# A change to a kernel

A Trainium2 kernel in raw Bass. Each change is traced through the code before it is run; then its result is given, and at the end why.

## The inputs

From the reference program:

~~~python
kernel_name = 'mk_macaron_d2_jaxref_r4_bed7a2'
~~~

The reference program's inputs, by name, type and shape:

~~~text
L0_attn_x: float32 [1, 4096, 256]
L0_attn_Wq: float32 [256, 256]
L0_attn_Wk: float32 [256, 256]
L0_attn_Wv: float32 [256, 256]
L0_attn_Wo: float32 [256, 256]
L0_attn_fmq_w: float32 [32, 32]
L0_attn_fmq_b: float32 [32]
L0_attn_fmk_w: float32 [32, 32]
L0_attn_fmk_b: float32 [32]
L0_attn_rms_w: float32 [32]
L0_ffn_router_w: float32 [8, 256]
L0_ffn_router_b: float32 [8]
L0_ffn_w_up: float32 [8, 512, 256]
L0_ffn_w_down: float32 [8, 256, 512]
L0_ffn_shared_w_up: float32 [1, 512, 256]
L0_ffn_shared_w_down: float32 [1, 256, 512]
L1_attn_Wqvk: float32 [256, 768]
L1_attn_Wo: float32 [256, 256]
L1_ffn_W_fc: float32 [1024, 256]
L1_ffn_W_proj: float32 [256, 1024]
~~~

## The kernel

This version passes the check below. Parts that the changes do not touch are left out, as marked.

~~~python
from contextlib import ExitStack
import concourse.bass as bass
from concourse import mybir
P = 128
D = 256
DC = D // P
EPS = 1e-5
F32 = mybir.dt.float32
F32R = mybir.dt.float32r
BF16 = mybir.dt.bfloat16
U32 = mybir.dt.uint32
ALU = mybir.AluOpType
ACT = mybir.ActivationFunctionType
AX_X = mybir.AxisListType.X
class Scope:
# ... lines 16 to 18 left out
        ctx.callback(self.release)
    def release(self):
        if self.sems:
            self.nc.clear_and_free_semaphores(self.sems)
            self.nc.all_engine_barrier()
    def sb(self, name, shape, dt=F32):
        return self.ctx.enter_context(self.nc.sbuf_tensor(f"{self.stage}_{name}", shape, dt))
    def ps(self, name, shape, dt=F32):
        return self.ctx.enter_context(self.nc.psum_tensor(f"{self.stage}_{name}", shape, dt))
# ... lines 28 to 35 stand in the diff
        raw=s.sb("ln_raw", [P, T, 6]), tmp=s.sb("ln_tmp", [P, 4, T]), mean=s.sb("ln_mean", [P, T]),
        var=s.sb("ln_var", [P, T]), std=s.sb("ln_std", [P, T]), rstd=s.sb("ln_rstd", [P, T]),
        raw_done=s.sem("ln_raw_done"), step=s.sem("ln_step"), var_done=s.sem("ln_var_done"),
        std_done=s.sem("ln_std_done"), rstd_done=s.sem("ln_rstd_done"))
def dve_stats(dve, x, T, ln, arrived=None):
    if arrived:
        share = T // len(arrived)
        for t in range(T):
            if t % share == 0:
# ... lines 45 to 55 left out
    dve.tensor_tensor(mean_diff, raw[:, :, 1], raw[:, :, 4], ALU.subtract).then_inc(step, 1)
    dve.tensor_tensor(dev_sum, raw[:, :, 2], raw[:, :, 5], ALU.add).then_inc(step, 1)
    dve.wait_ge(step, 3)
    dve.tensor_scalar(ln["mean"][:, :], mean_sum, 0.5, None, ALU.mult).then_inc(step, 1)
    dve.scalar_tensor_tensor(out=diff_sq, in0=mean_diff, scalar=0.25, in1=mean_diff,
                             op0=ALU.mult, op1=ALU.mult).then_inc(step, 1)
    dve.wait_ge(step, 5)
    dve.scalar_tensor_tensor(out=ln["var"][:, :], in0=dev_sum, scalar=1.0 / D, in1=diff_sq,
                             op0=ALU.mult, op1=ALU.add).then_inc(ln["var_done"], 1)
# ... lines 65 to 70 left out
def dve_normalise(dve, out, x, ln, t):
    return dve.tensor_scalar(out, x[:, t, :], ln["mean"][:, bass.ds(t, 1)], ln["rstd"][:, bass.ds(t, 1)],
                             ALU.subtract, ALU.mult)
def load_x(sp, core, x_dram, x_in, const_dram, const_in):
    T = core["T"]
# ... lines 76 to 82 left out
def stage_route(nc, core, stage, x1, x2, xn, route, router, weights, load=None):
    T, x = core["T"], core["x"]
    RING = 4
    G = T // RING
    E = router["E"]
    with ExitStack() as ctx:
        s = Scope(nc, ctx, stage)
        ln = stats_buffers(s, T)
        tr = [s.ps(f"tr{k}", [P, DC, P]) for k in range(RING)]
        xn_ready, tr_done = s.sem("xn_ready"), s.sem("tr_done")
        x1_done, x2_done = s.sem("x1_done"), s.sem("x2_done")
        rw = s.sb("rw", [P, DC, E])
        rb = s.sb("rb", [P, E])
        rw1, rw2 = s.sb("rw1", [P, DC, E], F32R), s.sb("rw2", [P, DC, E], F32R)
        lgT = s.sb("lgT", [E, RING * P])
        lg = s.sb("lg", [P, T, E])
        top = s.sb("top", [P, T, 8])
        top_at = s.sb("top_at", [P, T, 8], U32)
        at_f = s.sb("at_f", [P, T, 2])
        gap = s.sb("gap", [P, T])
        ex = s.sb("ex", [P, T])
        den = s.sb("den", [P, T])
        half = s.sb("half", [P, T])
        pick = s.sb("pick", [P, 2, T, E])
        mine = s.sb("mine", [P, T, E])
        before = s.sb("before", [P, P])
        ones = s.sb("ones", [P, P])
# ... lines 110 to 117 stand in the diff
        blank = s.sb("blank", [P, BLOCK * D // P]) if load else None
        blanked = s.sem("blanked")
        lgTp = s.ps("lgTp", [E, RING * P])
        lgp = s.ps("lgp", [P, T, E])
        rank = s.ps("rank", [P, 2, T, E])
        rw_in, rw_split, router_done = s.sem("rw_in"), s.sem("rw_split"), s.sem("router_done")
        lgT_done, turned = s.sem("lgT_done"), s.sem("turned")
        lg_done, top_done, at_done = s.sem("lg_done"), s.sem("top_done"), s.sem("at_done")
        gap_done, ex_done, wstep = s.sem("gap_done"), s.sem("ex_done"), s.sem("wstep")
        before_in, cleared, picked, mine_done, ranked, sstep = (s.sem(n) for n in (
            "before_in", "cleared", "picked", "mine_done", "ranked", "sstep"))
# ... lines 129 to 133 left out
        def _(sp):
# ... lines 135 to 139 left out
            for n, (dst, src, _, _) in enumerate(weights):
                sp.dma_start(dst[:, :], src).then_inc(weights_in[n], 16)
            if load:
                sp.wait_ge(cleared, 6)
                for j in range(BLOCKS):
                    sp.dma_start(route["slots_x"][j * BLOCK:(j + 1) * BLOCK, :].rearrange("(p r) d -> p (r d)", p=P),
                                 blank[:, :]).then_inc(blanked, 16)
                sp.wait_ge(blanked, 16 * BLOCKS)
        @block.gpsimd
        def _(pool):
            for k in range(2):
                pool.memset(run[k][:, 0:T, :], 0.0).then_inc(cleared, 1)
                pool.memset(ends[k][:, 0:E], 0.0).then_inc(cleared, 1)
# ... lines 153 to 155 left out
            for n, (raw, _, part1, part2) in enumerate(weights):
# ... lines 157 to 159 left out
                pool.tensor_tensor(part2[:, :], raw[:, :], part1[:, :].bitcast(F32), ALU.subtract)
        @block.vector
        def _(dve):
# ... lines 163 to 165 left out
            for t in range(RING):
                dve_normalise(dve, xn[:, t, :], x, ln, t).then_inc(xn_ready, 1)
# ... lines 168 to 170 left out
            dve.tensor_tensor(rw2[:, :, :], rw[:, :, :], rw1[:, :, :].bitcast(F32), ALU.subtract).then_inc(rw_split, 1)
            for t in range(T):
                dve.wait_ge(x1_done, t + 1)
                dve.tensor_tensor(x2[:, :, t * P:(t + 1) * P], tr[t % RING][:, :, :],
                                  x1[:, :, t * P:(t + 1) * P].bitcast(F32), ALU.subtract).then_inc(x2_done, 1)
                if t + RING < T:
                    dve_normalise(dve, xn[:, t + RING, :], x, ln, t + RING).then_inc(xn_ready, 1)
            dve.wait_ge(turned, G)
            dve.tensor_tensor(lg[:, :, :], lgp[:, :, :], rb[:, :].unsqueeze(1).broadcast_to([P, T, E]),
# ... lines 180 to 186 left out
            dve.tensor_tensor(gap[:, :], top[:, :, 1], top[:, :, 0], ALU.subtract).then_inc(gap_done, 1)
# ... lines 188 to 190 left out
            iota = core["iota"]
            for k in range(2):
                dve.tensor_tensor(pick[:, k, :, :], iota[:, 0:E].unsqueeze(1).broadcast_to([P, T, E]),
                                  at_f[:, :, k:k + 1].broadcast_to([P, T, E]), ALU.is_equal).then_inc(picked, 1)
# ... lines 195 to 201 left out
            dve.tensor_scalar(route["share"][:, 0, :], half[:, :], 0.5, None, ALU.mult).then_inc(wstep, 1)
            dve.wait_ge(wstep, 4)
            dve.tensor_tensor(route["share"][:, 1, :], ex[:, :], route["share"][:, 0, :], ALU.mult).then_inc(wstep, 1)
            dve.wait_ge(ranked, 1)
            dve.wait_ge(cleared, 5)
            dve.tensor_copy(run[0][:, T:2 * T, :], rank[:, 1, :, :]).then_inc(sstep, 1)
            n, shift = 1, 1
            while shift < T:
                a, b = run[(n - 1) % 2], run[n % 2]
                dve.wait_ge(sstep, n)
                dve.tensor_tensor(b[:, T:2 * T, :], a[:, T:2 * T, :], a[:, T - shift:2 * T - shift, :], ALU.add).then_inc(sstep, 1)
                n, shift = n + 1, shift * 2
# ... lines 214 to 225 stand in the diff
            for k, shift in enumerate((1, 2, 4)):
                a, b = ends[k % 2], ends[(k + 1) % 2]
                dve.wait_ge(sstep, n)
                dve.tensor_tensor(b[:, E:2 * E], a[:, E:2 * E], a[:, E - shift:2 * E - shift], ALU.add).then_inc(sstep, 1)
                n += 1
            dve.wait_ge(sstep, n)
            dve.tensor_scalar(base[:, :], ends[1][:, E - 1:2 * E - 1], float(BLOCK), None, ALU.mult).then_inc(sstep, 1)
            dve.tensor_tensor(passed[:, :, :], iota[:, 0:BLOCKS].unsqueeze(2).broadcast_to([P, BLOCKS, E]),
                              ends[1][:, E:2 * E].unsqueeze(1).broadcast_to([P, BLOCKS, E]), ALU.is_ge).then_inc(sstep, 1)
            dve.wait_ge(sstep, n + 2)
            dve.tensor_tensor(at_slot[:, :, :], at_slot[:, :, :], base[:, :].unsqueeze(1).broadcast_to([P, T, E]),
                              ALU.add).then_inc(sstep, 1)
            dve.tensor_reduce(expert[:, 0, :], passed[:, :, :], AX_X, ALU.add).then_inc(sstep, 1)
            dve.wait_ge(sstep, n + 4)
            for k in range(2):
                dve.tensor_tensor(pick[:, k, :, :], pick[:, k, :, :], at_slot[:, :, :], ALU.mult).then_inc(sstep, 1)
            dve.tensor_scalar(expert[:, 1, :], expert[:, 0, :], float(E - 1), None, ALU.min).then_inc(sstep, 1)
            dve.wait_ge(sstep, n + 7)
            for k in range(2):
                dve.tensor_reduce(slot[:, k, :], pick[:, k, :, :], AX_X, ALU.add).then_inc(sstep, 1)
            dve.tensor_copy(route["expert"][:, :], expert[:, 1, :]).then_inc(sstep, 1)
            dve.wait_ge(sstep, n + 10)
            dve.tensor_copy(route["slot"][:, :, :], slot[:, :, :]).then_inc(sstep, 1)
        @block.scalar
        def _(act):
            if load:
                act.wait_ge(const_in, 16 * len(CONSTANTS))
            act_std(act, ln, core["cols"][:, 0:1])
            def logits_out(n):
                act.wait_ge(router_done, n + 1)
                wait_if(act, turned, n)
                act.activation(lgT[:, :], lgTp[:, :], ACT.Copy).then_inc(lgT_done, 1)
            for t in range(T):
                act.wait_ge(tr_done, t + 1)
                act.activation(x1[:, :, t * P:(t + 1) * P], tr[t % RING][:, :, :], ACT.Copy).then_inc(x1_done, 1)
# ... lines 261 to 266 left out
        def _(pe):
            def transposes(t):
                pe.wait_ge(xn_ready, t + 1)
                for c in range(DC):
                    mm = pe.transpose(tr[t % RING][:, c, :], xn[:, t, c * P:(c + 1) * P], core["ident"][:, :])
# ... lines 272 to 279 left out
            def turn(n):
                for j in range(RING):
                    mm = pe.matmul(lgp[:, n * RING + j, :], lgT[:, j * P:(j + 1) * P], core["ident"][0:E, 0:E], start=True, stop=True)
# ... lines 283 to 299 left out
            pe.wait_ge(before_in, 16)
            pe.wait_ge(cleared, 5)
            pe.wait_ge(mine_done, 1)
            for k, w in enumerate((before, ones)):
                mm = pe.matmul(rank[:, k, :, :].rearrange("p t e -> p (t e)"), w[:, :],
                               mine[:, :, :].rearrange("p t e -> p (t e)"), start=True, stop=True)
            mm.then_inc(ranked, 1)
def stage_experts(nc, core, stage, x1, x2, xn, route, first_up, first_dn, up_dram, dn_dram, NE, gather):
# ... lines 308 to 326 stand in the diff
        yp = [s.ps(f"yp{u}", [P, 2, D]) for u in range(2)]
        tr = [s.ps(f"tr{c}", [P, N]) for c in range(DC)]
        scattered, up_in, dn_in = s.sem("scattered"), s.sem("up_in"), s.sem("dn_in")
        xr_in, stored = [s.sem(f"xr_in{k}") for k in range(2)], [s.sem(f"stored{k}") for k in range(2)]
        y_got = [s.sem(f"y_got{k}") for k in range(RING)]
        up1_done, up_split, dn1_done, dn_split = (s.sem(n) for n in ("up1_done", "up_split", "dn1_done", "dn_split"))
        hp_ready, act_done, h_split, yp_ready = (s.sem(n) for n in ("hp_ready", "act_done", "h_split", "yp_ready"))
        y_taken, tr_done, xb1_done, xb2_done = (s.sem(n) for n in ("y_taken", "tr_done", "xb1_done", "xb2_done"))
        half_added, added = s.sem("half_added"), s.sem("added")
        block = ctx.enter_context(nc.Block())
        @block.sync
        def _(sp):
# ... lines 339 to 351 stand in the diff
                sp.dma_start(raw_up[:, :], up_dram[bass.ds(e, 1), :, :].rearrange("e p n -> (e p) n")).then_inc(up_in, 16)
                if j >= 2:
                    store(j - 2)
                if j:
                    sp.wait_ge(dn_split, j)
                sp.dma_start(raw_dn[:, :], dn_dram[bass.ds(e, 1), :, :].rearrange("e p n -> (e p) n")).then_inc(dn_in, 16)
            store(BLOCKS - 2)
            store(BLOCKS - 1)
            if not gather:
                for k in range(2):
                    sp.wait_ge(stored[k], 16 * ((BLOCKS + 1 - k) // 2))
        @block.gpsimd
        def _(pool):
            for t in range(T):
                for k in range(2):
                    at = bass.IndirectOffsetOnAxis(ap=route["slot"][:, k, t:t + 1], axis=0)
                    pool.indirect_dma_start(slots_x[:, :], at, xn[:, t, :], None).then_inc(scattered, 16)
            for j in range(BLOCKS):
                n = G + j
                pool.wait_ge(up_in, 16 * (j + 1))
                pool.wait_ge(hp_ready, n * FT)
                pool.tensor_copy(up1[:, :], raw_up[:, :]).then_inc(up1_done, 1)
                pool.wait_ge(up1_done, j + 1)
                pool.tensor_tensor(up2[:, :], raw_up[:, :], up1[:, :].bitcast(F32), ALU.subtract).then_inc(up_split, 1)
                pool.wait_ge(dn_in, 16 * (j + 1))
                pool.wait_ge(yp_ready, n * 2)
                pool.tensor_copy(dn1[:, :], raw_dn[:, :]).then_inc(dn1_done, 1)
                pool.wait_ge(dn1_done, j + 1)
                pool.tensor_tensor(dn2[:, :], raw_dn[:, :], dn1[:, :].bitcast(F32), ALU.subtract).then_inc(dn_split, 1)
            if gather:
                for k in range(2):
                    pool.wait_ge(stored[k], 16 * ((BLOCKS + 1 - k) // 2))
            for t in range(T if gather else 0):
                if t >= RING:
                    pool.wait_ge(added, t - RING + 1)
                for k in range(2):
                    at = bass.IndirectOffsetOnAxis(ap=route["slot"][:, k, t:t + 1], axis=0)
# ... lines 389 to 402 stand in the diff
            def down(t, f):
                for k, (a, b) in enumerate(((h1, dn1), (h1, dn2), (h2, dn1))):
# ... lines 405 to 411 stand in the diff
                        if f == 0 and not first:
# ... lines 413 to 487 stand in the diff
                        tile = x[:, g * TT + 2 * u + i, :]
                        mm = dve.scalar_tensor_tensor(out=tile, in0=yp[u][:, i, :], scalar=0.5, in1=tile,
                                                      op0=ALU.mult, op1=ALU.add)
# ... lines 491 to 497 stand in the diff
                y = y_in[t % RING]
                dve.wait_ge(y_got[t % RING], 32 * (t // RING + 1))
                dve.scalar_tensor_tensor(out=y[:, 0, :], in0=y[:, 0, :], scalar=route["share"][:, 0, t:t + 1], in1=x[:, t, :],
                                         op0=ALU.mult, op1=ALU.add).then_inc(half_added, 1)
                dve.wait_ge(half_added, t + 1)
                dve.scalar_tensor_tensor(out=x[:, t, :], in0=y[:, 1, :], scalar=route["share"][:, 1, t:t + 1], in1=y[:, 0, :],
                                         op0=ALU.mult, op1=ALU.add).then_inc(added, 1)
def stats_of(dve, x, lo, hi, ln, part):
# ... lines 506 to 512 left out
    dve.tensor_tensor(mean_diff, raw[:, at, 1], raw[:, at, 4], ALU.subtract).then_inc(step, 1)
    dve.tensor_tensor(dev_sum, raw[:, at, 2], raw[:, at, 5], ALU.add).then_inc(step, 1)
    dve.wait_ge(step, part * 5 + 3)
    dve.tensor_scalar(ln["mean"][:, at], mean_sum, 0.5, None, ALU.mult).then_inc(step, 1)
    dve.scalar_tensor_tensor(out=diff_sq, in0=mean_diff, scalar=0.25, in1=mean_diff,
                             op0=ALU.mult, op1=ALU.mult).then_inc(step, 1)
    dve.wait_ge(step, part * 5 + 5)
    dve.scalar_tensor_tensor(out=ln["var"][:, at], in0=dev_sum, scalar=1.0 / D, in1=diff_sq,
                             op0=ALU.mult, op1=ALU.add).then_inc(ln["var_done"], 1)
# ... lines 522 to 527 left out
def stage_spikes(nc, core, stage, x1, x2, fc, pj, out_dram=None):
    T, x = core["T"], core["x"]
    STEPS, BETA, THRESHOLD = 5, 0.9, 1.0
    F = fc[0].shape[1] // DC
    FT = F // P
    HT, UT = 4, 3
    TT = 4
    N = TT * P
    groups = [(t, TT) for t in range(0, T - TT, TT)] + [(T - TT, TT // 2), (T - TT // 2, TT // 2)]
    G = len(groups)
# ... lines 538 to 540 left out
    with ExitStack() as ctx:
        s = Scope(nc, ctx, stage)
        ln = stats_buffers(s, T)
        xn = s.sb("xn", [P, TT, D])
        r = s.sb("r", [P, 2, N])
        h = s.sb("h", [P, HT, N])
        h1, h2 = s.sb("h1", [P, HT, N], F32R), s.sb("h2", [P, HT, N], F32R)
        y, mem, leak, spk = (s.sb(n, [P, TT, D]) for n in ("y", "mem", "leak", "spk"))
        hp = [s.ps(f"hp{f}", [P, N]) for f in range(UT)]
        trp = s.ps("trp", [P, N])
        yp = [s.ps(f"yp{k}", [P, TT, D]) for k in range(2)]
# ... lines 552 to 554 left out
        hp_ready, relu_done, act_done, h_split = (s.sem(n) for n in ("hp_ready", "relu_done", "act_done", "h_split"))
# ... lines 556 to 558 left out
        for (raw, src, first, second), c in ((fc, DC), (pj, 1)):
            for half in range(2):
                halves.append(tuple(w.rearrange("p (c n) -> p c n", c=c)[:, :, half * (DC * F // c // 2):(half + 1) * (DC * F // c // 2)]
                                    for w in (raw[:, :], src, first[:, :], second[:, :])))
        def turned(t):
            return [trp, *hp][t][:, 0:DC * P] if t < TT else trp[:, 0:DC * P]
        @block.sync
        def _(sp):
            for n, (raw, src, _, _) in enumerate(halves):
                sp.dma_start(raw, src).then_inc(weights_in[n], 16)
            if out_dram is not None:
                ov = out_dram.rearrange("(t p) d -> p t d", p=P)
                for g, (at, tiles) in enumerate(groups):
                    sp.wait_ge(neuron, g * L + L)
                    sp.dma_start(ov[:, at:at + tiles, :], x[:, at:at + tiles, :]).then_inc(stored, 16)
                sp.wait_ge(stored, 16 * G)
        @block.tensor
        def _(pe):
            def transposes(t):
# ... lines 578 to 580 left out
                for c in range(DC):
                    mm = pe.transpose(turned(t)[:, c * P:(c + 1) * P], xn[:, t % TT, c * P:(c + 1) * P], core["ident"][:, :])
                mm.then_inc(tr_done, 1)
            def up(g, f):
                n = g * FT + f
                tile, tiles = groups[g]
                cols = slice(tile * P, (tile + tiles) * P)
                if f == 0:
                    pe.wait_ge(x2_done, tile + tiles)
                if g == 0 and f % HT == 0:
                    pe.wait_ge(cast_done, f // HT + 1)
                if n >= UT:
                    pe.wait_ge(act_done, n + 1 - UT)
                k = 0
                for w, v in ((fc[2], x1), (fc[2], x2), (fc[3], x1)):
                    if k == 4 and g == 0 and f % HT == 0:
                        pe.wait_ge(split_done, f // HT + 1)
                    for c in range(DC):
                        at = c * F + f * P
                        mm = pe.matmul(hp[n % UT][:, 0:tiles * P], w[:, at:at + P], v[:, c, cols], start=(k == 0), stop=(k == 5))
                        k += 1
                mm.then_inc(hp_ready, 1)
            def down(g, f):
                n = g * FT + f
                if g == 0 and f % HT == 0:
                    pe.wait_ge(split_done, f // HT + 3)
                if f == 0 and g >= 2:
                    pe.wait_ge(neuron, (g - 2) * L + Y_READ)
                pe.wait_ge(h_split, n + 1)
                for t in range(groups[g][1]):
                    for k, (a, b) in enumerate(((h1, pj[2]), (h1, pj[3]), (h2, pj[2]))):
                        mm = pe.matmul(yp[g % 2][:, t, :], a[:, f % HT, t * P:(t + 1) * P], b[:, f * D:(f + 1) * D],
                                       start=(f == 0 and k == 0 and t % 2 == 0), stop=(f == FT - 1 and k == 2),
                                       skip_group_check=True)
                mm.then_inc(h_used, 1)
# ... lines 616 to 619 left out
            for g in range(G):
                for f in range(FT):
# ... lines 622 to 624 left out
                    elif 2 <= f < FT - 2:
# ... lines 626 to 628 left out
                    elif f >= FT - 2 and g + 1 < G:
                        up(g + 1, f - FT + 2)
                    down(g, f)
        @block.scalar
        def _(act):
            def cast(n):
                act.wait_ge(weights_in[n], 16)
                raw, _, first, _ = halves[n]
                act.activation(first, raw, ACT.Copy).then_inc(cast_done, 1)
            def turned_out(t):
                act.wait_ge(tr_done, t + 1)
                act.activation(x1[:, :, t * P:(t + 1) * P], turned(t).rearrange("p (c n) -> p c n", c=DC), ACT.Copy).then_inc(x1_done, 1)
            def squares(g, f):
                n = g * FT + f
                cols = groups[g][1] * P
                act.wait_ge(hp_ready, n + 1)
                if n >= 2:
                    act.wait_ge(act_done, n - 1)
                act.activation(r[:, n % 2, 0:cols], hp[n % UT][:, 0:cols], ACT.Relu).then_inc(relu_done, 1)
                act.wait_ge(relu_done, n + 1)
                if n >= HT:
                    act.wait_ge(h_split, n + 1 - HT)
                act.activation(h[:, n % HT, 0:cols], r[:, n % 2, 0:cols], ACT.Square)
                if n >= HT:
                    act.wait_ge(h_used, n + 1 - HT)
                act.activation(h1[:, n % HT, 0:cols], r[:, n % 2, 0:cols], ACT.Square).then_inc(act_done, 1)
            def copy_y(g):
                act.wait_ge(h_used, (g + 1) * FT)
                if g:
                    act.wait_ge(neuron, (g - 1) * L + 3)
                tiles = groups[g][1]
                act.activation(y[:, 0:tiles, :], yp[g % 2][:, 0:tiles, :], ACT.Copy).then_inc(y_ready, 1)
            std_of(act, *PARTS[0], ln, 0, core["cols"][:, 0:1])
# ... lines 662 to 664 left out
            std_of(act, *PARTS[1], ln, 1, core["cols"][:, 0:1])
# ... lines 666 to 669 left out
            for g in range(G):
                for f in range(FT):
                    if f == 0:
# ... lines 673 to 676 left out
                        if g == 0:
                            std_of(act, *PARTS[2], ln, 2, core["cols"][:, 0:1])
                    elif 2 <= f < FT - 2:
# ... lines 680 to 682 left out
                    elif f >= FT - 2 and g + 1 < G:
                        squares(g + 1, f - FT + 2)
            copy_y(G - 1)
        @block.gpsimd
        def _(pool):
            for n, (raw, _, first, second) in enumerate(halves):
                pool.wait_ge(cast_done, n + 1)
                pool.tensor_tensor(second, raw, first.bitcast(F32), ALU.subtract).then_inc(split_done, 1)
            for n in range(G * FT):
                pool.wait_ge(act_done, n + 1)
                if n >= HT:
                    pool.wait_ge(h_used, n + 1 - HT)
                cols = groups[n // FT][1] * P
                pool.tensor_tensor(h2[:, n % HT, 0:cols], h[:, n % HT, 0:cols], h1[:, n % HT, 0:cols].bitcast(F32),
                                   ALU.subtract).then_inc(h_split, 1)
        @block.vector
        def _(dve):
            def rest(t):
                dve.wait_ge(x1_done, t + 1)
                at = slice(t * P, (t + 1) * P)
                dve.tensor_tensor(x2[:, :, at], turned(t).rearrange("p (c n) -> p c n", c=DC), x1[:, :, at].bitcast(F32),
                                  ALU.subtract).then_inc(x2_done, 1)
            def normalise(t):
                if t < T:
                    dve_normalise(dve, xn[:, t % TT, :], x, ln, t).then_inc(xn_ready, 1)
            def part(tile, g):
                return tile[:, 0:groups[g][1], :]
            def first(g):
                dve.wait_ge(y_ready, g + 1)
                return dve.tensor_scalar(part(spk, g), part(y, g), THRESHOLD, None, ALU.is_gt)
            def decay(k):
                return lambda g: dve.scalar_tensor_tensor(out=part(leak, g), in0=part(mem if k > 1 else y, g), scalar=BETA,
                                                          in1=part(yp[g % 2], g), op0=ALU.mult, op1=ALU.add)
            def reset(k):
                return lambda g: dve.scalar_tensor_tensor(out=part(mem, g), in0=part(mem if k > 1 else y, g),
                                                          scalar=THRESHOLD, in1=part(leak, g), op0=ALU.is_gt,
                                                          op1=ALU.subtract, reverse1=True)
            def count(k):
                return lambda g: dve.scalar_tensor_tensor(out=part(spk, g), in0=part(mem, g), scalar=THRESHOLD,
                                                          in1=part(spk, g), op0=ALU.is_gt, op1=ALU.add)
            def add_to_x(g):
                at, tiles = groups[g]
# ... lines 725 to 762 left out
def stage_linear_attention(nc, core, stage, ins, slots_y, slot, share):
    T, x = core["T"], core["x"]
# ... lines 765 to 767 left out
    with ExitStack() as ctx:
        s = Scope(nc, ctx, stage)
        RING, PART, AHEAD = 8, 4, 6
# ... lines 771 to 784 left out
        xn, xT = s.sb("xn", [P, 2, D]), s.sb("xT", [P, 2, DC, P])
# ... lines 786 to 789 left out
        o, sq, on, oT = s.sb("o", [P, 2, D]), s.sb("sq", [P, 2, D]), s.sb("on", [P, 2, D]), s.sb("oT", [P, DC, P])
# ... lines 791 to 799 left out
        oTp, yp = bank4[:, 0:D].rearrange("p (c q) -> p c q", c=DC), bank4[:, D:2 * D]
# ... lines 801 to 816 left out
        def _(sp):
            for dst, src in ((w_nat[0], ins["lwq"]), (w_nat[1], ins["lwk"]), (wv, ins["lwv"]), (wo_raw, ins["lwo"])):
                sp.dma_start(dst[:, :, :], src.rearrange("p (c n) -> p c n", c=DC)).then_inc(w_in, 16)
            for dst, src in ((b_raw[0], ins["lbq"]), (b_raw[1], ins["lbk"]), (rms, ins["lrms"]), (keep, ins["keep_kq"])):
                sp.dma_start(dst[:, :], src).then_inc(w_in, 16)
            sp.wait_ge(zeroed, 2)
            for n, src in enumerate((ins["lfq"], ins["lfk"])):
                for j in range(4):
                    sp.dma_start(blocks[n][32 * j:32 * j + 32, 32 * j:32 * j + 32], src).then_inc(fm_in, 16)
# ... lines 826 to 828 left out
        def _(pool):
            pool.memset(half_neg[:, :], -0.5).then_inc(half_set, 1)
            pool.wait_ge(half_set, 1)
            def gather(t):
                if t >= RING:
                    pool.wait_ge(added, t - RING + 1)
                for k in range(2):
                    at = bass.IndirectOffsetOnAxis(ap=slot[:, k, t:t + 1], axis=0)
                    pool.indirect_dma_start(y_in[t % RING][:, k, :], None, slots_y[:, :], at).then_inc(y_got[t % RING], 16)
# ... lines 838 to 853 left out
        def _(pe):
# ... lines 855 to 930 left out
            def step(t, k, has_next, _):
# ... lines 932 to 936 left out
                first = isinstance(t, int) and t == 0
# ... lines 938 to 950 left out
        def _(act):
            for n, src in enumerate((qp, kp)):
                act.wait_ge(wf_ready, n + 1)
                act.activation(w_feat[n][:, :, :, 0, :], src[:, :, :].rearrange("p (c j) (h e) -> p c (j h) e", c=DC, e=32),
                               ACT.Copy).then_inc(wf_done, 1)
                act.activation(w_feat[n][:, :, :, 1, :], src[:, :, :].rearrange("p (c j) (h e) -> p c (j h) e", c=DC, e=32),
                               ACT.Copy, scale=-1.0).then_inc(wf_done, 1)
            act.wait_ge(prep, 3)
            def front(t, k):
                act.wait_ge(m["tr_done"], t + 1)
                wait_if(act, m["v_ready"], t - 1)
                act.activation(xT[:, k, :, :], trp, ACT.Copy).then_inc(m["xT_done"], 1)
# ... lines 963 to 967 left out
            def k_rows(t, k):
                act.wait_ge(m["kt_ready"], t + 1)
                act.activation(kt[:, k, :, :], ktp[:, :, :], ACT.Copy).then_inc(m["kt_done"], 1)
            def o_out(t, k):
                act.wait_ge(m["o_ready"], t + 1)
                wait_if(act, m["on_done"], t - 1)
                act.activation(o[:, k, :], op[:, :], ACT.Copy, scale=SCALE).then_inc(m["o_done"], 1)
# ... lines 975 to 985 left out
        def _(dve):
# ... lines 987 to 989 left out
            dve.sem_inc(m["S_done"], 1)
            def add_rows(t):
                y = y_in[t % RING]
                dve.wait_ge(y_got[t % RING], 32 * (t // RING + 1))
                dve.scalar_tensor_tensor(out=y[:, 0, :], in0=y[:, 0, :], scalar=share[:, 0, t:t + 1], in1=x[:, t, :],
                                         op0=ALU.mult, op1=ALU.add).then_inc(half_added, 1)
                dve.wait_ge(half_added, t + 1)
                dve.scalar_tensor_tensor(out=x[:, t, :], in0=y[:, 1, :], scalar=share[:, 1, t:t + 1], in1=y[:, 0, :],
                                         op0=ALU.mult, op1=ALU.add).then_inc(added, 1)
# ... lines 999 to 1002 left out
            def part_var(q):
# ... lines 1004 to 1007 left out
                dve.tensor_tensor(mean_diff, raw[:, at, 1], raw[:, at, 4], ALU.subtract).then_inc(ln_step, 1)
                dve.tensor_tensor(dev_sum, raw[:, at, 2], raw[:, at, 5], ALU.add).then_inc(ln_step, 1)
                dve.wait_ge(ln_step, 6 * q + 3)
                dve.tensor_scalar(ln["mean"][:, at], mean_sum, 0.5, None, ALU.mult).then_inc(ln_step, 1)
                dve.scalar_tensor_tensor(out=diff_sq, in0=mean_diff, scalar=0.25, in1=mean_diff,
                                         op0=ALU.mult, op1=ALU.mult).then_inc(ln_step, 1)
                dve.tensor_scalar(dev_sum, dev_sum, 1.0 / D, EPS, ALU.mult, ALU.add).then_inc(ln_step, 1)
                dve.wait_ge(ln_step, 6 * q + 6)
                dve.tensor_tensor(var[:, at], dev_sum, diff_sq, ALU.add).then_inc(var_done, 1)
            def normalise(t):
                dve.wait_ge(rstd_done, t // PART + 1)
                dve_normalise(dve, xn[:, t % 2, :], x, ln, t).then_inc(m["xn_ready"], 1)
# ... lines 1020 to 1025 left out
            for n in range(2):
                dve.tensor_tensor(b_col[n][:, :], b_raw[n][:, :], core["cols"][:, 1:2], ALU.mult).then_inc(prep, 1)
            dve.tensor_scalar(wo[:, :, :], wo_raw[:, :, :], rms[:, 0:1], None, ALU.mult).then_inc(prep, 1)
# ... lines 1029 to 1033 left out
            def mask(t, k):
                wait_if(dve, m["o_ready"], t - 1)
                for half in range(2):
                    dve.wait_ge(m["a_ready"], t * 2 + half + 1)
                    dve.tensor_tensor(am[:, k, 4 * half:4 * half + 4, :], ap[half][:, :, :],
                                      keep[:, :].unsqueeze(1).broadcast_to([P, 4, P]), ALU.mult).then_inc(m["masked"], 1)
# ... lines 1040 to 1043 left out
            def add_y(t):
                dve.wait_ge(m["y_ready"], t + 1)
                dve.tensor_tensor(x[:, t, :], yp, x[:, t, :], ALU.add).then_inc(m["x_done"], 1)
# ... lines 1047 to 1052 left out
            def norm_a(t, k):
# ... lines 1054 to 1056 left out
                dve.tensor_scalar(ms[:, k, :], ss[:, k, :], 1.0 / DV, EPS, ALU.mult, ALU.add).then_inc(m["ms_done"], 1)
            def norm_b(t, k):
                dve.wait_ge(m["rs_done"], t + 1)
                dve.tensor_tensor(on[:, k, :].rearrange("p (h e) -> p h e", e=DV),
                                  o[:, k, :].rearrange("p (h e) -> p h e", e=DV),
                                  rs[:, k, :].unsqueeze(2).broadcast_to([P, H, DV]), ALU.mult).then_inc(m["on_done"], 1)
            v_out(0, 0)
            def step(t, k, has_next, has_two):
                first = isinstance(t, int) and t == 0
# ... lines 1066 to 1083 left out
def stage_softmax_attention(nc, core, stage, ins):
    T = core["T"]
    Tok = T * P
    H, HD = 16, 16
    qk_parts = nc.dram_tensor(f"{stage}_qk_parts", (2, 2, H * HD, Tok), F32, kind="Internal").ap()
# ... lines 1089 to 1097 left out
def softmax_project(nc, core, stage, ins, qk_parts, v, H, HD):
    T, x = core["T"], core["x"]
    TT = 4
    G = T // TT
    N = TT * P
    with ExitStack() as ctx:
# ... lines 1104 to 1106 left out
        xn, xT = s.sb("xn", [P, 2, D]), s.sb("xT", [P, 2, DC, N])
        parts = [s.sb(f"parts{j}", [P, 2, N], F32R) for j in range(4)]
# ... lines 1109 to 1124 left out
        def _(sp):
            sp.dma_start(w[:, :, :], ins["swqvk"].rearrange("p (c n) -> p c n", c=DC)).then_inc(w_in, 16)
            with sp.Fori(0, G) as g:
                for j in range(4):
                    sp.wait_ge(m["part2"], g * 4 + (j + 1))
                    dst = qk_parts[j // 2, :, (j % 2) * P:(j % 2 + 1) * P, bass.ts(g, N)]
                    sp.dma_start(dst.rearrange("a p n -> p a n"), parts[j][:, :, :].bitcast(F32)).then_inc(stored[j], 16)
# ... lines 1132 to 1164 left out
        def _(act):
            act_std(act, ln, core["cols"][:, 0:1])
            def xT_out(t, k, gk, j):
                act.wait_ge(m["tr_done"], t + 1)
                act.activation(xT[:, gk, :, j * P:(j + 1) * P], trp[k][:, :, :], ACT.Copy).then_inc(m["xT_done"], 1)
            for t in range(TT):
                xT_out(t, t % 2, 0, t)
            def step(g, k, position):
                if position != "last":
                    wait_if(act, m["v_ready"], g * TT)
                for j in range(4):
# ... lines 1176 to 1178 left out
                    act.activation(parts[j][:, 0, :], qp[j][:, :], ACT.Copy).then_inc(m["part1"], 1)
# ... lines 1180 to 1183 left out
        def _(dve):
            dve_stats(dve, x, T, ln)
            def normalise(t, k):
                wait_if(dve, m["tr_done"], t - 1)
                dve_normalise(dve, xn[:, k, :], x, ln, t).then_inc(m["xn_ready"], 1)
            for t in range(TT):
                normalise(t, t % 2)
            def step(g, k, position):
                if position != "last":
                    normalise(g * TT + TT, 0)
                for j in range(4):
                    n = g * 4 + j
                    dve.wait_ge(m["part1"], n + 1)
                    dve.tensor_tensor(parts[j][:, 1, :], qp[j][:, :], parts[j][:, 0, :].bitcast(F32),
                                      ALU.subtract).then_inc(m["part2"], 1)
# ... lines 1199 to 1205 left out
def heads_plan(G, TG, LAG, LEAD):
    steps = [(g, kt) for g in range(G) for kt in range(TG * (g + 1))]
    NS, N = len(steps), TG * P
    tiles = [(t, c) for t in range(TG * G) for c in range(t // TG + 1)]
# ... lines 1210 to 1224 left out
    for period in range(4):
        at, done, n = [[] for _ in steps], 0, 0
        for i, (g, kt) in enumerate(steps):
            cols = columns(g, kt)
# ... lines 1229 to 1265 left out
def softmax_heads(nc, core, stage, ins, qk_parts, v, o_all, H, HD):
    T = core["T"]
    Tok = T * P
    PAIRS = H // 2
    TG = 4
    G = T // TG
    N = TG * P
# ... lines 1273 to 1275 left out
    P_RING, ST_RING, A_RING, LAG = 4, 3, 2, 2
    HN = N // 2
    steps, first, at, ends = heads_plan(G, TG, LAG, 10 * TG)
# ... lines 1279 to 1305 left out
    NB0, NB = ring(False, True)[1], ring(True, True)[1]
# ... lines 1307 to 1315 left out
    with ExitStack() as ctx:
# ... lines 1317 to 1355 left out
        def _(sp):
            for n, name in enumerate(("hide_qk2", "ident2")):
                sp.dma_start(mask_raw[:, n, :, :], ins[name]).then_inc(mask_in, 16)
            def load(pair, k, piece):
                cols = slice(piece * N, (piece + 1) * N)
                for h in range(2):
                    rows = bass.ds((pair * 2 + h) * HD, HD)
                    b = 64 * h
                    for n, part in enumerate((0, 0, 1)):
                        sp.dma_start(qs[k][b + n * HD:b + (n + 1) * HD, cols].bitcast(F32), qk_parts[0, part, rows, cols]).then_inc(qk_in[k], 16)
                    src = qk_parts[1, 0:2, rows, cols]
                    sp.dma_start(ks[k][b:b + 2 * HD, cols].bitcast(F32), src).then_inc(qk_in[k], 16)
                    sp.dma_start(ks[k][b + 2 * HD:b + 3 * HD, cols].bitcast(F32), qk_parts[1, 0, rows, cols]).then_inc(qk_in[k], 16)
# ... lines 1369 to 1392 left out
        def _(pool):
# ... lines 1394 to 1403 left out
            def take_v(pair, k):
                if not (isinstance(pair, int) and pair < 2):
                    pool.wait_ge(m["pv_done"], pair * NS - NS)
                pool.tensor_tensor(vh[k][:, :, :, 0:HD], v[:, :, bass.ds(pair * 2, 2), :],
                                   zero[:, :].unsqueeze(2).unsqueeze(3).broadcast_to([P, T, 2, HD]), ALU.add).then_inc(m["vh_ready"], 1)
            def maxima_parts(pair, g):
# ... lines 1410 to 1413 left out
                pool.tensor_tensor(neg_parts[k][:, :, 0, :], neg[k][:, :, :],
                                   zero[:, :].unsqueeze(2).broadcast_to([P, 2, TG]), ALU.add).then_inc(m["part1_done"], 1)
                pool.wait_ge(m["part1_done"], n + 1)
                pool.tensor_tensor(neg_parts[k][:, :, 1, :], neg[k][:, :, :], neg_parts[k][:, :, 0, :].bitcast(F32),
                                   ALU.subtract).then_inc(m["parts_done"], 1)
            def normalise(pair, g, place):
# ... lines 1420 to 1423 left out
                pool.tensor_tensor(o_all[:, g * TG:(g + 1) * TG, bass.ds(pair * 2, 2), :], og[k][:, :, :, 0:HD],
                                   rden[k][:, :, :, :].broadcast_to([P, TG, 2, HD]), ALU.mult).then_inc(m["norm_done"], 1)
            def hide(pair, i, lo):
                pool.wait_ge(m["exp_done"], pair * (2 * NS) + 2 * i + 5)
                pool.sem_inc(m["exp_seen"], 1)
# ... lines 1429 to 1431 left out
            pool.sem_inc(m["parts_done"], 2)
            pool.sem_inc(m["norm_done"], 2)
# ... lines 1434 to 1560 left out
        def _(act):
            act.wait_ge(mask_in, 32)
            for n, dst in enumerate((hide_qk, ident)):
                act.activation(dst[:, :, :], mask_raw[:, n, :, :], ACT.Copy).then_inc(const_done, 1)
# ... lines 1565 to 1603 left out
        def _(dve):
# ... lines 1605 to 1619 left out
            def take_out(pair, g, place, slot, count):
                n = pair * G + g
                src = ap[slot][:, 0, 0:2 * P].rearrange("p (j h q e) -> p j h q e", j=2, h=2, q=2)
# ... lines 1623 to 1645 left out
def softmax_output(nc, core, stage, ins, o_all, H, HD):
    T, x = core["T"], core["x"]
    with ExitStack() as ctx:
# ... lines 1649 to 1652 left out
        yp = [s.ps(f"yp{k}", [P, D]) for k in range(4)]
# ... lines 1654 to 1690 left out
def build(nc, ins, out_dram):
    Tok = ins["x"].shape[0]
    T = Tok // P
    with ExitStack() as ctx:
        s = Scope(nc, ctx, "core")
        NE = ins["up"].shape[0]
        core = dict(T=T, x=s.sb("x", [P, T, D]), ident=s.sb("ident", [P, P]), cols=s.sb("cols", [P, 4]),
                    iota=s.sb("iota", [P, 32]))
        slot, share = s.sb("slot", [P, 2, T], U32), s.sb("share", [P, 2, T])
        slots_x, slots_y = (nc.dram_tensor(n, (BLOCKS * BLOCK, D), F32, kind="Internal").ap() for n in ("slots_x", "slots_y"))
        for n, kind in enumerate(STAGES):
            if kind in ("moe", "spike"):
                with ExitStack() as parts:
# ... lines 1704 to 1706 left out
                    first, second = (ins["up"][NE - 1], ins["dn"][NE - 1]) if kind == "moe" else (ins["fc"], ins["proj"])
# ... lines 1708 to 1712 left out
                    if kind == "moe":
                        xn = sp.sb("xn", [P, T, D])
# ... lines 1715 to 1727 left out
def kernel(**inputs):
# ... lines 1729 to 1742 left out
    cols = np.zeros((P, 4), np.float32)
# ... lines 1744 to 1779 left out
    for name, v in arrays.items():
        ins[name] = nc.dram_tensor(f"in_{name}", v.shape, mybir.dt.from_np(v.dtype), kind="ExternalInput").ap()
# ... lines 1782 to 1785 left out
~~~

## The check

Each version is built for the chip and then run in the instruction-level simulator with its race detector on. The run must end, and the outputs must be finite and agree with the reference within bounds. A version can fail by a data race, a semaphore race, a deadlock, NaN or inf, wrong values, a read of memory that it has not written, or a refusal by the build. The simulator fills memory that was never written with NaN and refuses most reads of bytes that still belong to an earlier tile.

## Change 1, to the kernel above

~~~diff
--- before.py
+++ after.py
@@ -28,8 +28,8 @@
     def sem(self, name):
         self.sems.append(self.nc.alloc_semaphore(name=f"{self.stage}_{name}"))
         return self.sems[-1]
-BLOCK = 512
-BLOCKS = 23
+BLOCK = 384
+BLOCKS = 29
 CONSTANTS = ("ident", "cols", "iota")
 def stats_buffers(s, T):
     return dict(
@@ -110,8 +110,9 @@
         run = [s.sb(f"run{k}", [P, 2 * T, E]) for k in range(2)]
         at_slot = s.sb("at_slot", [P, T, E])
         slot = s.sb("slot", [P, 2, T])
-        many = s.sb("many", [P, E, E])
-        fills, base = s.sb("fills", [P, E]), s.sb("base", [P, E])
+        MOST = (T * P + BLOCK - 1) // BLOCK
+        many = s.sb("many", [P, E, MOST])
+        fills, base = s.sb("fills", [P, MOST]), s.sb("base", [P, E])
         ends = [s.sb(f"ends{k}", [P, 2 * E]) for k in range(2)]
         passed = s.sb("passed", [P, BLOCKS, E])
         expert = s.sb("expert", [P, 2, BLOCKS])
@@ -214,12 +215,12 @@
             total = run[(n - 1) % 2]
             dve.wait_ge(sstep, n)
             dve.tensor_tensor(at_slot[:, :, :], rank[:, 0, :, :], total[:, T - 1:2 * T - 1, :], ALU.add).then_inc(sstep, 1)
-            dve.tensor_scalar(fills[:, :], iota[:, 0:E], float(BLOCK), None, ALU.mult).then_inc(sstep, 1)
+            dve.tensor_scalar(fills[:, :], iota[:, 0:MOST], float(BLOCK), None, ALU.mult).then_inc(sstep, 1)
             n += 2
             held = total[:, 2 * T - 1, :]
             dve.wait_ge(sstep, n)
-            dve.tensor_tensor(many[:, :, :], held.unsqueeze(2).broadcast_to([P, E, E]),
-                              fills[:, :].unsqueeze(1).broadcast_to([P, E, E]), ALU.is_gt).then_inc(sstep, 1)
+            dve.tensor_tensor(many[:, :, :], held.unsqueeze(2).broadcast_to([P, E, MOST]),
+                              fills[:, :].unsqueeze(1).broadcast_to([P, E, MOST]), ALU.is_gt).then_inc(sstep, 1)
             dve.wait_ge(sstep, n + 1)
             dve.tensor_reduce(ends[0][:, E:2 * E], many[:, :, :], AX_X, ALU.add).then_inc(sstep, 1)
             n += 2
@@ -308,19 +309,19 @@
     T, x = core["T"], core["x"]
     F = up_dram.shape[2] // DC
     FT = F // P
-    TT = BLOCK // P
+    TT, TB = 4, BLOCK // P
     G = T // TT
-    N = BLOCK
+    N, NB = TT * P, BLOCK
     slots_x, slots_y = route["slots_x"], route["slots_y"]
     with ExitStack() as ctx:
         s = Scope(nc, ctx, stage)
         (raw_up, _, up1, up2), (raw_dn, _, dn1, dn2) = first_up, first_dn
         h = s.sb("h", [P, FT, N])
         h1, h2 = s.sb("h1", [P, FT, N], F32R), s.sb("h2", [P, FT, N], F32R)
-        xr = [s.sb(f"xr{k}", [P, TT, D]) for k in range(2)]
-        xb1 = [s.sb(f"xb1{k}", [P, DC, N], F32R) for k in range(2)]
-        xb2 = [s.sb(f"xb2{k}", [P, DC, N], F32R) for k in range(2)]
-        y_out = [xn[:, k * TT:(k + 1) * TT, :] for k in range(2)]
+        xr = [s.sb(f"xr{k}", [P, TB, D]) for k in range(2)]
+        xb1 = [s.sb(f"xb1{k}", [P, DC, NB], F32R) for k in range(2)]
+        xb2 = [s.sb(f"xb2{k}", [P, DC, NB], F32R) for k in range(2)]
+        y_out = [xn[:, k * TB:(k + 1) * TB, :] for k in range(2)]
         RING = 8
         y_in = [xn[:, 2 * TT + 2 * k:2 * TT + 2 * k + 2, :] for k in range(RING)]
         hp = [s.ps(f"hp{f}", [P, N]) for f in range(FT)]
@@ -339,13 +340,13 @@
             sp.wait_ge(scattered, 16 * 2 * T)
             def store(j):
                 sp.wait_ge(y_taken, (G + j) * 2 + 2)
-                out = slots_y[j * N:(j + 1) * N, :].rearrange("(t p) d -> p t d", p=P)
+                out = slots_y[j * NB:(j + 1) * NB, :].rearrange("(t p) d -> p t d", p=P)
                 sp.dma_start(out, y_out[j % 2]).then_inc(stored[j % 2], 16)
             for j in range(BLOCKS):
                 e = sp.value_load(route["expert"][0:1, j:j + 1], min_val=0, max_val=NE - 2)
                 if j >= 2:
                     sp.wait_ge(tr_done, j - 1)
-                src = slots_x[j * N:(j + 1) * N, :].rearrange("(t p) d -> p t d", p=P)
+                src = slots_x[j * NB:(j + 1) * NB, :].rearrange("(t p) d -> p t d", p=P)
                 sp.dma_start(xr[j % 2][:, :, :], src).then_inc(xr_in[j % 2], 16)
                 if j:
                     sp.wait_ge(up_split, j)
@@ -389,14 +390,14 @@
                     pool.indirect_dma_start(y_in[t % RING][:, k, :], None, slots_y[:, :], at).then_inc(y_got[t % RING], 16)
         @block.tensor
         def _(pe):
-            def ups(n, parts, first):
+            def ups(n, parts, cols, first):
                 for f in range(FT):
                     if not first:
                         pe.wait_ge(act_done, n * FT + f + 1 - FT)
                     k = 0
                     for w, v in parts:
                         for c in range(DC):
-                            mm = pe.matmul(hp[f][:, :], w[:, c * F + f * P:c * F + (f + 1) * P], v[c],
+                            mm = pe.matmul(hp[f][:, 0:cols], w[:, c * F + f * P:c * F + (f + 1) * P], v[c],
                                            start=(k == 0), stop=(k == 5))
                             k += 1
                     mm.then_inc(hp_ready, 1)
@@ -405,7 +406,7 @@
                     mm = pe.matmul(yp[t // 2][:, t % 2, :], a[:, f, t * P:(t + 1) * P], b[:, f * D:(f + 1) * D],
                                    start=(f == 0 and k == 0), stop=(f == FT - 1 and k == 2))
                 return mm
-            def downs(n, first):
+            def downs(n, tiles, first):
                 for f in range(FT - 1):
                     pe.wait_ge(h_split, n * FT + f + 1)
                     for u in range(2):
@@ -413,75 +414,84 @@
                             pe.wait_ge(y_taken, n * 2 - 1 + u)
                         down(2 * u, f)
                 pe.wait_ge(h_split, n * FT + FT)
-                for u in range(2):
-                    down(2 * u, FT - 1)
-                for u in range(2):
+                if tiles % 2:
+                    down(0, FT - 1)
+                else:
+                    for u in range(2):
+                        down(2 * u, FT - 1)
+                for f in range(FT):
+                    mm = down(1, f)
+                mm.then_inc(yp_ready, 1)
+                if tiles % 2:
+                    mm = down(2, FT - 1)
+                else:
                     for f in range(FT):
-                        mm = down(2 * u + 1, f)
-                    mm.then_inc(yp_ready, 1)
+                        mm = down(3, f)
+                mm.then_inc(yp_ready, 1)
             def transposes(j, k):
                 pe.wait_ge(xr_in[k], (j // 2 + 1) * 16)
                 if j:
                     pe.wait_ge(xb2_done, j * DC)
                 for c in range(DC):
-                    for t in range(TT):
+                    for t in range(TB):
                         mm = pe.transpose(tr[c][:, t * P:(t + 1) * P], xr[k][:, t, c * P:(c + 1) * P], core["ident"][:, :])
                 mm.then_inc(tr_done, 1)
             for g in range(G):
                 at = slice(g * N, (g + 1) * N)
                 v1, v2 = ([v[:, c, at] for c in range(DC)] for v in (x1, x2))
-                ups(g, ((up1, v1), (up1, v2), (up2, v1)), g == 0)
-                downs(g, g == 0)
+                ups(g, ((up1, v1), (up1, v2), (up2, v1)), N, g == 0)
+                downs(g, TT, g == 0)
             transposes(0, 0)
             for j in range(BLOCKS):
                 k = j % 2
                 v1, v2 = ([v[k][:, c, :] for c in range(DC)] for v in (xb1, xb2))
                 pe.wait_ge(xb2_done, (j + 1) * DC)
                 pe.wait_ge(up_split, j + 1)
-                ups(G + j, ((up1, v1), (up1, v2), (up2, v1)), False)
+                ups(G + j, ((up1, v1), (up1, v2), (up2, v1)), NB, False)
                 if j + 1 < BLOCKS:
                     transposes(j + 1, 1 - k)
                 pe.wait_ge(dn_split, j + 1)
-                downs(G + j, False)
+                downs(G + j, TB, False)
         @block.scalar
         def _(act):
-            def silus(n, first):
+            def silus(n, cols, first):
                 for f in range(FT):
                     act.wait_ge(hp_ready, n * FT + f + 1)
                     if not first:
                         act.wait_ge(h_split, n * FT + f + 1 - FT)
-                    act.activation(h[:, f, :], hp[f][:, :], ACT.Silu)
-                    act.activation(h1[:, f, :], hp[f][:, :], ACT.Silu).then_inc(act_done, 1)
+                    act.activation(h[:, f, 0:cols], hp[f][:, 0:cols], ACT.Silu)
+                    act.activation(h1[:, f, 0:cols], hp[f][:, 0:cols], ACT.Silu).then_inc(act_done, 1)
             def turned_out(j, k):
                 act.wait_ge(tr_done, j + 1)
                 for c in range(DC):
-                    act.activation(xb1[k][:, c, :], tr[c][:, :], ACT.Copy).then_inc(xb1_done, 1)
+                    act.activation(xb1[k][:, c, :], tr[c][:, 0:NB], ACT.Copy).then_inc(xb1_done, 1)
             for g in range(G):
-                silus(g, g == 0)
+                silus(g, N, g == 0)
             turned_out(0, 0)
             for j in range(BLOCKS):
                 k = j % 2
-                silus(G + j, False)
+                silus(G + j, NB, False)
                 if j + 1 < BLOCKS:
                     turned_out(j + 1, 1 - k)
                 for u in range(2):
                     act.wait_ge(yp_ready, (G + j) * 2 + u + 1)
                     if j >= 2 and u == 0:
                         act.wait_ge(stored[k], 16 * (j // 2))
-                    act.activation(y_out[k][:, 2 * u:2 * u + 2, :], yp[u][:, :, :], ACT.Copy).then_inc(y_taken, 1)
+                    rows = min(2, TB - 2 * u)
+                    act.activation(y_out[k][:, 2 * u:2 * u + rows, :], yp[u][:, 0:rows, :], ACT.Copy).then_inc(y_taken, 1)
         @block.vector
         def _(dve):
-            def splits(n):
+            def splits(n, cols):
                 for f in range(FT):
                     dve.wait_ge(act_done, n * FT + f + 1)
-                    dve.tensor_tensor(h2[:, f, :], h[:, f, :], h1[:, f, :].bitcast(F32), ALU.subtract).then_inc(h_split, 1)
+                    dve.tensor_tensor(h2[:, f, 0:cols], h[:, f, 0:cols], h1[:, f, 0:cols].bitcast(F32), ALU.subtract).then_inc(h_split, 1)
             def turned_rest(j, k):
                 for c in range(DC):
                     dve.wait_ge(xb1_done, j * DC + c + 1)
-                    dve.tensor_tensor(xb2[k][:, c, :], tr[c][:, :], xb1[k][:, c, :].bitcast(F32),
+                    dve.tensor_tensor(xb2[k][:, c, :], tr[c][:, 0:NB], xb1[k][:, c, :].bitcast(F32),
                                       ALU.subtract).then_inc(xb2_done, 1)
             for g in range(G):
-                splits(g)
+                splits(g, N)
                 for u in range(2):
                     dve.wait_ge(yp_ready, g * 2 + u + 1)
                     for i in range(2):
@@ -491,7 +501,7 @@
                     mm.then_inc(y_taken, 1)
             turned_rest(0, 0)
             for j in range(BLOCKS):
-                splits(G + j)
+                splits(G + j, NB)
                 if j + 1 < BLOCKS:
                     turned_rest(j + 1, 1 - j % 2)
             for t in range(T if gather else 0):
~~~

### Trace

**Step 1. The hunks, in order.**
- Constants: `BLOCK` 512→384, `BLOCKS` 23→29. This reaches `slots_x`/`slots_y`, `blank`, `passed`, `expert`, `base` and the loop counts.
- `stage_route` buffers: new `MOST`; `many` becomes [P, E, MOST] and `fills` [P, MOST].
- `stage_route` vector: `fills` from `iota[:, 0:MOST]`, and the `is_gt` broadcasts become [P, E, MOST].
- `stage_experts` sizes: `TT` fixed at 4, `TB` = 3, `N` = 512, `NB` = 384; `xr`, `xb1`, `xb2` and `y_out` shrink.
- Sync: `store` and the load rows use `NB`.
- PE: `ups` takes `cols`, `downs` takes `tiles` and is reordered, `transposes` runs over `TB`.
- Scalar: `silus` takes `cols`, `turned_out` reads `0:NB`, and `y_out` copies `rows` tiles.
- Vector: `splits` takes `cols`, `turned_rest` reads `0:NB`.

**Step 2. Are 29 blocks enough?** The shift loop `(1, 2, 4)` spans 8 experts, so E = 8. The old 23 fits 2·4096/512 + 7, which gives T = 32 and 4096 tokens. With 384, the sum of ceil(n_e/384) is at most floor((8192 + 8·383)/384) = floor(11256/384) = 29. The worst split just fits, and the largest slot stays below 29·384 = 11136, the row count of `slots_x`.

**Step 3. The count of blocks per expert.** `MOST` = (4096 + 383)//384 = 11. One expert holds at most 4096 tokens, because its two picks per token differ. `held > 384·m` for m = 0..10 counts ceil(held/384): 4096 exceeds 3840 and gives 11, 384 gives 1, 0 gives 0. The old E columns would have capped the count at 8, so widening was needed, and `tensor_reduce` over X still writes E values into `ends[0][:, E:2 * E]`. The broadcasts agree: `held` is [P, 8] unsqueezed at axis 2, `fills` is [P, 11] unsqueezed at axis 1.

`iota` is [P, 32], so `0:MOST` = 11 and `0:BLOCKS` = 29 stay inside it. The increments on `sstep` keep their number, so every `n` wait holds. `float(BLOCK)` is 384, and all products are exact in fp32.

**Step 4. Space.** In the route stage `many` gains 96 B per partition, `fills` 12, `passed` 192 and `expert` 48, while `blank` goes from 4096 to 3072 B. The net change is downward. In the experts stage `xr` loses 2 KiB and `xb1`/`xb2` lose 4 KiB. The PSUM shapes are unchanged: `hp`, `yp` and `tr` still take one bank each.

**Step 5. Blanking.** The DRAM side is 384 rows viewed `"(p r) d -> p (r d)"` with r = 3, so 768 elements, equal to `BLOCK * D // P`. The final wait is 16·29 = 464 for 29 DMAs. The memset of `blank` is in left-out lines. All 11136 rows get finite data before the scatter.

**Step 6. The xn aliases.** `y_out[0]` is tiles 0..2 and `y_out[1]` tiles 3..5. `y_in[k]` starts at 2·4 + 2k, so tiles 8..23 of 32, apart from `y_out`. Can `y_out` overwrite rows that the scatter still reads? Sync has `sp.wait_ge(scattered, 16 * 2 * T)` = 1024 before the first `xr` load, and `y_out` depends on that load through `xr_in`, the transposes and `yp_ready`. The full count covers every scatter.

**Step 7. `downs` with three tiles.** The two column halves of `yp[u]` share a bank, and `start` clears the bits of the whole bank. Is any partial sum cut off?
- For f = 0..FT−2, PE issues `down(0, f)` into bank yp0 and `down(2, f)` into yp1.
- Then `down(0, FT - 1)` closes tile 0.
- `down(1, f)` for all f starts in yp0. Its `start` clears the bits of tile 0's columns, but tile 0 gets no more matmuls and the data stays. The Trainium skill's PSUM page says that `first_mm` clears bits, not data.
- `yp_ready` rises, then `down(2, FT - 1)` finishes tile 2 in yp1. Nothing else started in yp1 since tile 2's f = 0, so it accumulates.
- `yp_ready` rises again, two per n as before.

With four tiles the order is `down(0)`, `down(2)`, all of tile 1, increment, all of tile 3, increment, which matches the removed loops.

**Step 8. Bank conflicts on yp.** After the first `yp_ready`, Scalar reads yp0 while PE writes yp1: separate banks. The next trip's `down(0, 0)` waits for `y_taken` ≥ 2n−1 and `down(2, 0)` for ≥ 2n, so each bank has been copied out first. At n = G the values 2G−1 and 2G come from Vector. Scalar's first increment follows `yp_ready` 2G+1, which PE reaches only after its wait for 2G, so the two incrementing engines never mix.

**Step 9. The y copy.** u = 0 gives rows = 2, u = 1 gives min(2, 3−2) = 1: `y_out[k][:, 2:3, :]` from `yp[1][:, 0:1, :]`, exactly tile 2. The half that this trip does not write is not read. `store` moves [P, 3, D] against `NB` rows as "(t p) d", t = 3.

**Step 10. Columns.** In blocks, `ups` writes `hp[f][:, 0:384]` from `v[k][:, c, :]`, 384 wide. `silus` and `splits` cover `0:384`, and `down` reads tiles 0..2, up to column 384. Transposes write three tiles of `tr[c]`, and both readers take `0:NB`. Dense groups keep 512 throughout. Nothing unwritten is read.

**Step 11. Reuse of h, tr and weights.** Could Scalar overwrite `h1` at n+1 while PE still reads it at n? `silus` waits for `hp_ready` of n+1, and those `ups` are issued after `downs(n)`; the tensor engine page says matmuls complete in program order. `transposes(j)` waits for `xb2_done` ≥ 2j, after Vector's reads of both banks. Pool rewrites `dn1` after `yp_ready` ≥ 2n; the second increment now sits on `down(2, FT - 1)`, the last reader in the trip.

**Step 12. Odd and even block counts.** 29 blocks give 15 stores on `stored[0]` and 14 on `stored[1]`. The waits compute (30)//2 = 15 and (29)//2 = 14. Scalar's `stored[k]` wait at j = 28 is 16·14, the fourteen earlier even stores 0..26. The final `store(27)` and `store(28)` wait for `y_taken` 2(G+j)+2, which Scalar reaches without needing them.

**Step 13. What cannot be seen.** The allocation of `route["expert"]` is left out, as is how `value_load` handles registers over 29 trips rather than 23. No printed line makes either fail.

**Step 14. Weighing.** No fault was found. The riskiest piece is the reordered accumulation in `downs`; it is closed by `mm = down(2, FT - 1)` being alone in yp1 and by tile 0 ending before tile 1 starts. The block bound of 29 is tight but exact. The forecast is a pass.

Verdict before the run: it passes the check (chance of passing: 90 in 100).

### Result

The version passed the check. It also gave the right result on a Trainium2 chip.

## Why change 1 passed

A near version failed with a semaphore race:

~~~text
SemaphoreRace: Activation (I-5016) waits for semaphore $122 experts0_yp_ready >= 17, which can be met by PE (I-2577) (incremented it to 17) and also by PE (I-2578) (incremented it to 18): on hardware the wait may pass after either.
~~~

From that version to this one:

~~~diff
--- before.py
+++ after.py
@@ -111,6 +111,7 @@
         at_slot = s.sb("at_slot", [P, T, E])
         slot = s.sb("slot", [P, 2, T])
-        many = s.sb("many", [P, E, E])
-        fills, base = s.sb("fills", [P, E]), s.sb("base", [P, E])
+        MOST = (T * P + BLOCK - 1) // BLOCK
+        many = s.sb("many", [P, E, MOST])
+        fills, base = s.sb("fills", [P, MOST]), s.sb("base", [P, E])
         ends = [s.sb(f"ends{k}", [P, 2 * E]) for k in range(2)]
         passed = s.sb("passed", [P, BLOCKS, E])
@@ -215,10 +216,10 @@
             dve.wait_ge(sstep, n)
             dve.tensor_tensor(at_slot[:, :, :], rank[:, 0, :, :], total[:, T - 1:2 * T - 1, :], ALU.add).then_inc(sstep, 1)
-            dve.tensor_scalar(fills[:, :], iota[:, 0:E], float(BLOCK), None, ALU.mult).then_inc(sstep, 1)
+            dve.tensor_scalar(fills[:, :], iota[:, 0:MOST], float(BLOCK), None, ALU.mult).then_inc(sstep, 1)
             n += 2
             held = total[:, 2 * T - 1, :]
             dve.wait_ge(sstep, n)
-            dve.tensor_tensor(many[:, :, :], held.unsqueeze(2).broadcast_to([P, E, E]),
-                              fills[:, :].unsqueeze(1).broadcast_to([P, E, E]), ALU.is_gt).then_inc(sstep, 1)
+            dve.tensor_tensor(many[:, :, :], held.unsqueeze(2).broadcast_to([P, E, MOST]),
+                              fills[:, :].unsqueeze(1).broadcast_to([P, E, MOST]), ALU.is_gt).then_inc(sstep, 1)
             dve.wait_ge(sstep, n + 1)
             dve.tensor_reduce(ends[0][:, E:2 * E], many[:, :, :], AX_X, ALU.add).then_inc(sstep, 1)
@@ -414,13 +415,18 @@
                         down(2 * u, f)
                 pe.wait_ge(h_split, n * FT + FT)
-                for u in range(2):
-                    mm = down(2 * u, FT - 1)
-                for u in range(2):
-                    if 2 * u + 1 < tiles:
-                        for f in range(FT):
-                            mm = down(2 * u + 1, f)
-                        mm.then_inc(yp_ready, 1)
                 if tiles % 2:
-                    pe.sem_inc(yp_ready, 1)
+                    down(0, FT - 1)
+                else:
+                    for u in range(2):
+                        down(2 * u, FT - 1)
+                for f in range(FT):
+                    mm = down(1, f)
+                mm.then_inc(yp_ready, 1)
+                if tiles % 2:
+                    mm = down(2, FT - 1)
+                else:
+                    for f in range(FT):
+                        mm = down(3, f)
+                mm.then_inc(yp_ready, 1)
             def transposes(j, k):
                 pe.wait_ge(xr_in[k], (j // 2 + 1) * 16)
~~~

The riskiest edit is in `downs`. A block now has three tiles, so `yp[1]` holds no odd tile to carry the second `yp_ready` increment.

The near version supplied it with `pe.sem_inc(yp_ready, 1)` straight after `mm.then_inc(yp_ready, 1)` on tile 1. The message names two PE increments, to 17 and 18, either of which can meet Activation's wait for 17. With G = 8, 17 is 2G + 1, the u = 0 wait of the first block. I-2577 is likely tile 1's matmul and I-2578 the `sem_inc`.

The deciding rule is in the Trainium skill's PSUM page: a sequencer-only increment waits for earlier instructions to be dispatched, not completed. It could therefore land first, and Scalar would read `yp[0]` while PE still writes it.

Here tile 2's last matmuls move behind tile 1, and `mm = down(2, FT - 1)` carries the second increment. Both increments are attached to matmuls, which the TensorE page says complete in program order. So 17 means `yp[0]` is finished and 18 means `yp[1]` is. Tile 2's sum survives the move because nothing else starts a group in `yp[1]`. The kernel before the change attached both increments to the matmuls of tiles 1 and 3.

The trace in hindsight. The forecast was right. Steps 7 and 11 decided it: two `yp_ready` increments per trip, the second on `down(2, FT - 1)`, the last reader, with matmuls completing in program order. Neither step asked whether the wait for the first increment could be met by the second, which is how the near version failed. Step 4 is too broad where it says that the net change in the route stage is downward: `blank` is allocated only if `load` is given, and without it the four listed growths add 348 B per partition. Step 5 rested on left-out lines for the memset of `blank`, and step 13 left the allocation of `route["expert"]` open. The pass settles both for the tested input. The worst split in step 2, which fills 29 blocks, is arithmetic and not shown by the run.

To carry over. When a change drops the matmul that carried a semaphore increment, check that the replacement is attached to an engine instruction that finishes that wait's data or comes after it on that engine, or to a drain behind it. A bare `pe.sem_inc` behind a matmul's increment can overtake it.
